# Pre-norm graph stack: neighbour quantiles, neighbour mean, adjacency-biased attention, graph convolution

A Trainium2 kernel in Tile, and a series of changes to it. Each change is traced through the code, then its result is given.

For each pair of batches, `first` normalises `x` and ranks every feature column by a sorting network on VectorE; for each batch it builds per-bucket counts and words with TensorE so that `picks` can select six order statistics per node. `rest` then runs the neighbour mean, the attention with `adj` as a score term, and the last graph convolution, adding each into `xr`. `together` traces `first` of one batch and `rest` of the batch before it in alternation, so the two halves share the engines. PSUM tiles come from one pool `ps`: tag `pa` serves `first`, tag `pb` serves `rest`, and `acc` sums the groups of `picks`. Tile derives the semaphores from the tile accesses, and the `bufs` count of each tag decides how many tiles may be live.

## The inputs

The reference program's inputs, by name, type and shape:

~~~text
x: float32 [16, 1024, 64]
adj: float32 [16, 1024, 1024]
nodemask: bool [16, 1024]
L0_gnn_W1: float32 [64, 128]
L0_gnn_b1: float32 [128]
L0_gnn_W2: float32 [128, 64]
L0_gnn_b2: float32 [64]
L2_gnn_W_qkv: float32 [1536, 64]
L2_gnn_W_proj: float32 [64, 512]
L2_gnn_b_proj: float32 [64]
L2_gnn_W_gamma: float32 [2, 64]
L2_gnn_b_gamma: float32 [2]
L3_gnn_weight: float32 [64, 64]
L3_gnn_bias: float32 [64]
~~~

## The kernel

This version passes the check below.

~~~python
from contextlib import ExitStack
import concourse.bass as bass
import concourse.tile as tile
from concourse import mybir
from concourse._compat import with_exitstack
from concourse.masks import make_identity
F32 = mybir.dt.float32
BF = mybir.dt.bfloat16
HP = mybir.dt.float16
I32 = mybir.dt.int32
I16 = mybir.dt.int16
U8 = mybir.dt.uint8
AF = mybir.ActivationFunctionType
OP = mybir.AluOpType
AX = mybir.AxisListType
PSUM = bass.MemoryType.PSUM
DRAM = bass.MemoryType.DRAM
P = 128
EPS = 1e-5
T_THRESH = 10
TAUW = (0.25, 0.5, 0.25)
NQ = 6
NBK = 64
BKW = 16
KHI = 65536.0
TOP = 2.0 ** 23
MID = 1600.0
LOW = 2048.0
@with_exitstack
def tile_preln_adj_stack(
    ctx: ExitStack,
    tc: tile.TileContext,
    x: bass.AP,
    adj: bass.AP,
    nodemask: bass.AP,
    W1: bass.AP,
    b1: bass.AP,
    W2: bass.AP,
    b2: bass.AP,
    WqkvT: bass.AP,
    WprojT: bass.AP,
    b_proj: bass.AP,
    WgT: bass.AP,
    b_gamma: bass.AP,
    W3: bass.AP,
    b3: bass.AP,
    out: bass.AP,
):
    nc = tc.nc
    B, N, D = x.shape
    C = N // P
    H = 8
    HD = W1.shape[1]
    NH = N // 512
    NG = D // 8
    SCALE = float(D) ** -0.5
    const = ctx.enter_context(tc.tile_pool(name="const", bufs=1))
    dram = ctx.enter_context(tc.tile_pool(name="dram", bufs=2, space=DRAM))
    ps = ctx.enter_context(tc.tile_pool(name="ps", bufs=1, space=PSUM))
    def a4(name, shape=(P, N), dt=F32):
        return sb.tile(list(shape), dt, tag="a4", bufs=5, name=name)
    def tb(name, shape, dt):
        return sb.tile(list(shape), dt, tag="tb", bufs=6, name=name)
    def a2(name, shape=(P, 512), dt=F32):
        return sb.tile(list(shape), dt, tag="a2", bufs=4, name=name)
    def pa(name, shape=(P, 512), dt=F32):
        return ps.tile(list(shape), dt, tag="pa", bufs=4, name=name)
    def b4(name, shape=(P, N), dt=F32):
        return sb.tile(list(shape), dt, tag="b4", bufs=2, name=name)
    def b2_(name, shape=(P, 512), dt=F32):
        return sb.tile(list(shape), dt, tag="b2", bufs=3, name=name)
    def pb(name, shape=(P, 512), dt=F32):
        return ps.tile(list(shape), dt, tag="pb", bufs=3, name=name)
    def small(name, shape, dt=F32, bufs=3):
        return sb.tile(list(shape), dt, tag="s_" + name, bufs=bufs, name=name)
    scr = ctx.enter_context(ExitStack())
    scrp = scr.enter_context(tc.tile_pool(name="scr", bufs=1))
    def sc(name, shape=(P, P), dt=F32):
        return scrp.tile(list(shape), dt, name=name)
    scr_i = sc("scr_i", (P, 5, P), I32)
    scr_f = sc("scr_f", (P, 3, P))
    identf = const.tile([P, P], F32, name="identf")
    make_identity(nc, identf)
    ident = const.tile([P, P], BF, name="ident")
    nc.vector.tensor_copy(ident, identf)
    identh = const.tile([P, P], HP, name="identh")
    nc.vector.tensor_copy(identh, identf)
    rev_i = sc("rev_i", (P, N), I32)
    nc.gpsimd.iota(rev_i, pattern=[[1, N]], base=0, channel_multiplier=0)
    rev_a = sc("rev_a", (P, N), I32)
    rev_b = sc("rev_b", (P, N), I32)
    nc.vector.memset(rev_a, 0)
    for b_ in range(N.bit_length() - 1):
        up = N.bit_length() - 2 - 2 * b_
        nc.vector.tensor_scalar(
            rev_b, rev_i, 1 << b_, abs(up), op0=OP.bitwise_and,
            op1=OP.logical_shift_left if up >= 0 else OP.logical_shift_right,
        )
        nc.vector.tensor_tensor(rev_a, rev_a, rev_b, OP.bitwise_or)
    rev = sc("rev", (P, N), HP)
    nc.vector.tensor_copy(rev, rev_a)
    rev_d = dram.tile([P, N], HP, name="rev_d")
    nc.sync.dma_start(rev_d, rev)
    not_i = const.tile([P, P], BF, name="not_i")
    nc.vector.tensor_scalar(not_i, identf, -1.0, 1.0, op0=OP.mult, op1=OP.add)
    fmp_i = scr_i[:, 0, :]
    nc.gpsimd.iota(fmp_i, pattern=[[1, P]], base=0, channel_multiplier=-1)
    fmp = scr_f[:, 0, :]
    nc.vector.tensor_copy(fmp, fmp_i)
    dif_k = const.tile([P, P], BF, name="dif_k")
    nc.vector.scalar_tensor_tensor(dif_k, fmp, 2.0, identf, op0=OP.is_equal, op1=OP.subtract)
    nc.vector.tensor_scalar(dif_k, dif_k, KHI, None, op0=OP.mult)
    nc.vector.memset(dif_k[:, 0:2], 0.0)
    less_h = const.tile([P, P], HP, name="less_h")
    nc.vector.tensor_scalar(less_h, identf, -LOW, None, op0=OP.mult)
    prow_i = scr_i[:, 1, :]
    nc.gpsimd.iota(prow_i, pattern=[[0, P]], base=0, channel_multiplier=1)
    fcol_i = scr_i[:, 2, :]
    nc.gpsimd.iota(fcol_i, pattern=[[1, P]], base=0, channel_multiplier=0)
    par_i = scr_i[:, 3, :]
    sel_w = const.tile([P, 2, 2 * BKW], HP, name="sel_w")
    nc.vector.tensor_scalar(par_i, prow_i, 1, None, op0=OP.bitwise_and)
    par = const.tile([P, 2], F32, name="par")
    nc.vector.tensor_copy(par[:, 1:2], par_i[:, 0:1])
    nc.vector.tensor_scalar(par[:, 0:1], par[:, 1:2], -1.0, 1.0, op0=OP.mult, op1=OP.add)
    for c2 in range(2):
        cols = slice(c2 * BKW, (c2 + 1) * BKW)
        for i, w in enumerate((1.0, LOW)):
            nc.vector.tensor_scalar(
                sel_w[:, i, cols], fcol_i[:, :BKW], 0.0, w, op0=OP.mult, op1=OP.add
            )
            nc.vector.tensor_scalar(sel_w[:, i, cols], sel_w[:, i, cols], par[:, c2 : c2 + 1], None, op0=OP.mult)
    def bits_reversed(x, bits, n, name):
        r, u = sc(name + "_r", (P, n), I32), sc(name + "_u", (P, n), I32)
        nc.vector.memset(r, 0)
        for i in range(bits):
            up = bits - 1 - 2 * i
            nc.vector.tensor_scalar(
                u, x, 1 << i, abs(up), op0=OP.bitwise_and,
                op1=OP.logical_shift_left if up >= 0 else OP.logical_shift_right,
            )
            nc.vector.tensor_tensor(r, r, u, OP.bitwise_or)
        return r
    pblk = scr_i[:, 3, :]
    same = scr_f[:, 1, :]
    fblk = scr_i[:, 4, :]
    nc.vector.tensor_scalar(fblk, fcol_i, 4, None, op0=OP.logical_shift_right)
    fpl = sc("fpl", (P, P), I32)
    nc.vector.tensor_scalar(fpl, fcol_i, 15, None, op0=OP.bitwise_and)
    fplr = bits_reversed(fpl, 4, P, "fpl")
    ppl = sc("ppl", (P, P), I32)
    nc.vector.tensor_scalar(ppl, prow_i, 15, None, op0=OP.bitwise_and)
    pplr = bits_reversed(ppl, 4, P, "ppl")
    nc.vector.tensor_scalar(pblk, prow_i, 4, None, op0=OP.logical_shift_right)
    nc.vector.tensor_tensor(same, pblk, fblk, OP.is_equal)
    to30 = const.tile([P, 1], I32, name="to30")
    nc.vector.tensor_scalar(to30, pplr[:, 0:1], -1.0, 30.0, op0=OP.mult, op1=OP.add)
    tri = scr_f[:, 2, :]
    nc.vector.tensor_tensor(tri, pplr, fplr, OP.is_le)
    nc.vector.tensor_tensor(tri, tri, same, OP.mult)
    nc.vector.tensor_scalar(tri, tri, 0.5, None, op0=OP.mult)
    nth = const.tile([P, P], BF, name="nth")
    nc.vector.scalar_tensor_tensor(nth, identf, -32.0, tri, op0=OP.mult, op1=OP.add)
    less_k = const.tile([P, P], BF, name="less_k")
    nc.vector.tensor_scalar(less_k, identf, -1.0 / KHI, None, op0=OP.mult)
    sel_t = const.tile([P, 2, 32], F32, name="sel_t")
    nc.vector.memset(sel_t, 0.0)
    for i in range(2):
        nc.vector.tensor_tensor(sel_t[:, i, 8 * i : 8 * i + 8], pblk[:, 0:8], fcol_i[:, 0:8], OP.is_equal)
    sel_c = const.tile([P, 2 * (D - 8) + 8], F32, name="sel_c")
    nc.vector.memset(sel_c, 0.0)
    nc.vector.tensor_scalar(pblk, prow_i, 7, None, op0=OP.bitwise_and)
    nc.vector.tensor_tensor(sel_c[:, D - 8 : D], pblk[:, 0:8], fcol_i[:, 0:8], OP.is_equal)
    tab_d = const.tile([P, 2, P], F32, name="tab_d")
    fbk = sc("fbk", (P, P), I32)
    nc.vector.tensor_scalar(fbk, fcol_i, 1, None, op0=OP.logical_shift_right)
    pbk = sc("pbk", (P, P), I32)
    nc.vector.tensor_scalar(pbk, prow_i, 63, None, op0=OP.bitwise_and)
    pbkr = bits_reversed(pbk, 6, P, "pbk")
    for e in range(2):
        nc.vector.tensor_tensor(tab_d[:, e, :], fbk, pbkr, OP.is_equal)
    nc.vector.tensor_scalar(pbkr, pbkr, 1.0, None, op0=OP.add)
    fnx = sc("fnx", (P, P))
    nc.vector.tensor_tensor(fnx, fbk, pbkr, OP.is_equal)
    nc.vector.tensor_scalar(pbk, prow_i, 6, None, op0=OP.logical_shift_right)
    for e in range(2):
        nc.vector.tensor_tensor(tab_d[:, e, :], tab_d[:, e, :], fnx, OP.subtract)
        ph_ = sc("ph_", (P, P))
        nc.vector.tensor_scalar(ph_, pbk, float(e), None, op0=OP.is_equal)
        nc.vector.tensor_tensor(tab_d[:, e, :], tab_d[:, e, :], ph_, OP.mult)
    ident2 = const.tile([P, D], F32, name="ident2")
    nc.vector.tensor_tensor(ident2, identf[:, :D], identf[:, D:], OP.add)
    ones = const.tile([P, P], BF, name="ones")
    nc.vector.memset(ones, 1.0)
    iota_b = const.tile([P, NBK, 2], BF, name="iota_b")
    nc.vector.tensor_copy(iota_b.rearrange("p b s -> p (b s)"), fbk)
    one_i = const.tile([P, 1], I32, name="one_i")
    nc.vector.memset(one_i, 1)
    mid_c = const.tile([P, 3], F32, name="mid_c")
    nc.vector.memset(mid_c[:, 0:1], MID)
    nc.vector.memset(mid_c[:, 1:2], MID * LOW)
    nc.vector.memset(mid_c[:, 2:3], -MID)
    sel_q = const.tile([P, NQ, 2 * BKW], BF, name="sel_q")
    for q in range(NQ):
        nc.vector.tensor_scalar(
            sel_q[:, q, :], prow_i[:, : 2 * BKW], float(q), KHI, op0=OP.is_equal, op1=OP.mult
        )
    nc.vector.memset(sel_q[32:33], TOP)
    q_half = const.tile([P, 2], I32, name="q_half")
    nc.vector.tensor_scalar(q_half[:, 0:1], prow_i[:, 0:1], 1, None, op0=OP.logical_shift_right)
    nc.vector.tensor_scalar(q_half[:, 1:2], prow_i[:, 0:1], 1, None, op0=OP.bitwise_and)
    q_tau = const.tile([P, 1], F32, name="q_tau")
    nc.vector.tensor_scalar(q_tau, q_half[:, 0:1], 1.0, None, op0=OP.add)
    q_add = const.tile([P, 1], F32, name="q_add")
    nc.vector.tensor_scalar(q_add, q_half[:, 1:2], 3.0, None, op0=OP.mult)
    nc.vector.memset(q_tau[32:33], 0.0)
    nc.vector.memset(q_add[32:33], 4.0)
    r_tau = const.tile([P, 1], F32, name="r_tau")
    w_one = const.tile([P, 1], F32, name="w_one")
    w_frac = const.tile([P, 1], F32, name="w_frac")
    rq_i = const.tile([P, 3], I32, name="rq_i")
    rq_f = const.tile([P, 3], F32, name="rq_f")
    nc.vector.tensor_scalar(rq_i[:, 0:1], prow_i[:, 0:1], 5, None, op0=OP.logical_shift_right)
    nc.vector.tensor_scalar(
        rq_i[:, 1:2], prow_i[:, 0:1], 3, 3, op0=OP.logical_shift_right, op1=OP.bitwise_and
    )
    nc.vector.tensor_scalar(rq_f[:, 0:1], rq_i[:, 1:2], 4.0, rq_i[:, 0:1], op0=OP.mult, op1=OP.add)
    nc.vector.memset(r_tau, 0.0)
    nc.vector.memset(w_one, 0.0)
    nc.vector.memset(w_frac, 0.0)
    for q in range(NQ):
        wt = TAUW[q // 2]
        for dst, val in (
            (r_tau, q // 2 + 1.0), (w_one, (1 - q % 2) * wt), (w_frac, (2 * (q % 2) - 1) * wt / 4)
        ):
            nc.vector.tensor_scalar(
                rq_f[:, 1:2], rq_f[:, 0:1], float(q), val, op0=OP.is_equal, op1=OP.mult
            )
            nc.vector.tensor_tensor(dst, dst, rq_f[:, 1:2], OP.add)
    at = const.tile([P, C, NBK + 1, 2], BF, name="at")
    nc.vector.memset(at, 0.0)
    w1 = const.tile([P, HD], F32, name="w1")
    for s in range(2):
        nc.sync.dma_start(w1[s * D : (s + 1) * D, :], W1)
    w2 = const.tile([HD, D], F32, name="w2")
    nc.sync.dma_start(w2, W2)
    b1c = const.tile([HD, 1], F32, name="b1c")
    nc.sync.dma_start(b1c, b1.rearrange("(h o) -> h o", o=1))
    wqkv = const.tile([P, 3 * H * D], F32, name="wqkv")
    nc.sync.dma_start(wqkv[:D, :], WqkvT)
    nc.sync.dma_start(wqkv[D:, : H * D], WqkvT[:, : H * D])
    wproj = const.tile([P, 4, 2, D], F32, name="wproj")
    nc.vector.memset(wproj, 0.0)
    for e in range(2):
        rows = slice(e * D, (e + 1) * D)
        nc.sync.dma_start(
            wproj[rows, :, e, :], WprojT.rearrange("(k p) o -> p k o", p=P)[rows]
        )
    wg = const.tile([D, 2], F32, name="wg")
    nc.sync.dma_start(wg, WgT)
    w3 = const.tile([D, D], F32, name="w3")
    nc.sync.dma_start(w3, W3)
    def row(src, n, name):
        t = const.tile([P, n], F32, name=name)
        nc.sync.dma_start(t, src.rearrange("(o n) -> o n", o=1).to_broadcast([P, n]))
        return t
    b2r = row(b2, D, "b2r")
    bpr = row(b_proj, D, "bpr")
    bgr = row(b_gamma, 2, "bgr")
    b3r = row(b3, D, "b3r")
    scr.close()
    sb = ctx.enter_context(tc.tile_pool(name="sb", bufs=1))
    mk_u = a2("mk_u", (B * C, P), U8)
    nc.sync.dma_start(mk_u, nodemask.rearrange("b (c p) -> (b c) p", p=P))
    mk_f = a2("mk_f", (B * C, P))
    nc.vector.tensor_scalar(mk_f, mk_u, 0.0, None, op0=OP.not_equal)
    mk_p = pa("mk_p", (P, B * C))
    nc.tensor.transpose(mk_p, mk_f, identf[: B * C, : B * C])
    mask = const.tile([P, B * C], F32, name="mask")
    nc.vector.tensor_copy(mask, mk_p)
    def bc(ap, shape):
        return ap.to_broadcast(list(shape))
    def act(out_, in_, func=AF.Copy, **kw):
        nc.scalar.activation(out_, in_, func, **kw)
    def norm_relu(xr, h, t2):
        sh = [P, C, D]
        mean = small("mean", [P, C])
        nc.vector.tensor_reduce(mean, xr, AX.X, OP.add)
        nc.vector.tensor_scalar(mean, mean, 1.0 / D, None, op0=OP.mult)
        d = t2("d", (P, C, D))
        nc.vector.tensor_tensor(d, xr, bc(mean[:, :, None], sh), OP.subtract)
        sq = t2("sq", (P, C, D))
        act(sq, d, AF.Square)
        ve = small("ve", [P, C])
        nc.vector.tensor_reduce(ve, sq, AX.X, OP.add)
        nc.vector.tensor_scalar(ve, ve, 1.0 / D, EPS, op0=OP.mult, op1=OP.add)
        sd = small("sd", [P, C])
        act(sd, ve, AF.Sqrt)
        r = small("r", [P, C])
        nc.vector.reciprocal(r, sd)
        e = small("e", [P, C])
        nc.vector.tensor_tensor(e, r, r, OP.mult)
        nc.vector.tensor_tensor(e, e, ve, OP.mult)
        nc.vector.tensor_scalar(e, e, -0.5, 1.5, op0=OP.mult, op1=OP.add)
        nc.vector.tensor_tensor(r, r, e, OP.mult)
        nc.vector.scalar_tensor_tensor(h, d, 0.0, bc(r[:, :, None], sh), op0=OP.max, op1=OP.mult)
    def to_cols(h, hT, rows):
        n = h.shape[2]
        for s in range(NH):
            pt = pb("pt", (n, 4, P))
            for c in range(4):
                nc.tensor.transpose(pt[:, c, :], h[:, 4 * s + c, :], identf)
            nc.scalar.copy(hT[rows, s * 512 : (s + 1) * 512], pt[rows].rearrange("d c p -> d (c p)"))
    def chunk_cols(ad, name):
        aT = sb.tile([P, C, P], F32, tag="bt", bufs=2, name=name)
        for s in range(2):
            pt = pb("pcols", (P, 4, P))
            for c in range(4):
                j = 4 * s + c
                nc.tensor.transpose(pt[:, c, :], ad[:, j * P : (j + 1) * P], identf)
            nc.scalar.copy(aT[:, 4 * s : 4 * s + 4, :], pt)
        return aT
    def adj_rows(b, c):
        ad = sb.tile([P, N], F32, tag="adj", bufs=3, name="ad")
        nc.sync.dma_start(ad, adj[b, c * P : (c + 1) * P, :])
        return ad
    def dilate(b):
        rems = [tb("rem", (P, 2, N), BF) for _ in range(C // 2)]
        valid = sb.tile([P, C, N], BF, tag="valid", bufs=1, name="valid")
        for c in range(C):
            blk = slice(c * P, (c + 1) * P)
            nb = sb.tile([P, N], BF, tag="cw", bufs=9, name="nb")
            nc.vector.tensor_scalar(nb, adj_rows(b, c), 0.0, None, op0=OP.is_gt)
            nc.vector.tensor_tensor(nb[:, blk], nb[:, blk], not_i, OP.mult)
            cum = sb.tile([P, N], HP, tag="cw", bufs=9, name="cumn")
            nc.vector.tensor_tensor_scan(cum, nb, nb, 0.0, OP.add, OP.max)
            m = cum[:, N - 1 : N]
            do = small("do", [P, 1])
            nc.vector.tensor_scalar(
                do, m, float(T_THRESH), mask[:, b * C + c : b * C + c + 1], op0=OP.is_gt, op1=OP.mult
            )
            mi = small("mi", [P, 1], I32)
            nc.vector.tensor_scalar(mi, m, 1.0, None, op0=OP.add)
            nc.vector.tensor_scalar(mi, mi, 1, None, op0=OP.logical_shift_right)
            sk = small("sk", [P, 3])
            nc.vector.tensor_scalar(sk[:, 0:1], mi, 1.0, do, op0=OP.add, op1=OP.mult)
            nc.vector.tensor_scalar(sk[:, 1:2], sk[:, 0:1], -1.5, 1.5, op0=OP.mult, op1=OP.add)
            nc.vector.tensor_scalar(sk[:, 2:3], sk[:, 0:1], 0.5, -0.5, op0=OP.mult, op1=OP.add)
            act(cum, cum, AF.Abs, bias=sk[:, 1:2])
            rem = rems[c // 2][:, c % 2, :]
            nc.vector.tensor_scalar(rem, cum, sk[:, 2:3], None, op0=OP.is_equal)
            nc.vector.tensor_tensor(rem, rem, nb, OP.mult)
            nc.vector.tensor_tensor(nb, nb, rem, OP.subtract)
            nc.vector.tensor_tensor(nb[:, blk], nb[:, blk], ident, OP.add)
            pt = pa("pv", (P, C, P), BF)
            for j in range(C):
                nc.tensor.transpose(pt[:, j, :], nb[:, j * P : (j + 1) * P], ident)
            nc.scalar.copy(valid[:, :, blk], pt)
            yield 8.0
        for j in range(C):
            nc.vector.tensor_tensor(valid[:, j, :], valid[:, j, :], rems[j // 2][:, j % 2, :], OP.is_gt)
        yield valid
    def ranks(V):
        L = N.bit_length() - 1
        F = V
        steps = []
        for l in range(L):
            for k in range(l, -1, -1):
                steps.append((l, k))
        half = N // 2
        def sides(X, l, k):
            st = 1 << (L - 1 - k)
            v = X.rearrange("p (u two s) -> p u two s", two=2, s=st)
            lo, hi = v[:, :, 0, :], v[:, :, 1, :]
            return lo, (hi[:, ::-1, :] if k == l else hi), hi
        def like(X, k):
            return X.rearrange("p (u s) -> p u s", s=1 << (L - 1 - k))
        md = dram.tile([(len(steps) + 1) // 2, P, 2, half], HP, name="md")
        for n, (l, k) in enumerate(steps):
            G = sb.tile([P, N], F32, tag="a4", bufs=5, name="sv")
            lo, hi, _ = sides(F, l, k)
            olo, _, ohi = sides(G, l, k)
            if n % 2 == 0:
                m = sb.tile([P, 2, half], HP, tag="cw", bufs=9, name="sm")
            nc.vector.tensor_tensor(like(m[:, n % 2, :], k), lo, hi, OP.is_gt)
            nc.vector.tensor_tensor(olo, lo, hi, OP.min)
            nc.vector.tensor_tensor(ohi, lo, hi, OP.max)
            if n % 2 == 1 or n == len(steps) - 1:
                nc.sync.dma_start(md[n // 2, :, : n % 2 + 1, :], m[:, : n % 2 + 1, :])
            F = G
            yield 1.6
        vs = dram.tile([P, N], F32, name="vs_d")
        nc.sync.dma_start(vs, F)
        R = sb.tile([P, N], HP, tag="v", bufs=8, name="rev")
        nc.sync.dma_start(R, rev_d)
        last = (len(steps) - 1) // 2
        def fetch(i):
            m = sb.tile([P, 2, half], HP, tag="cw", bufs=9, name="sb")
            w = min(2, len(steps) - 2 * i)
            nc.sync.dma_start(m[:, :w, :], md[i, :, :w, :])
            return m
        back = [fetch(i) for i in range(last, last - 3, -1)]
        for n in range(len(steps) - 1, -1, -1):
            l, k = steps[n]
            if n % 2 == 1 or n == len(steps) - 1:
                m = back.pop(0)
                if n // 2 >= 3:
                    back.append(fetch(n // 2 - 3))
            G = sb.tile([P, N], HP, tag="v", bufs=8, name="sr")
            lo, _, hi = sides(R, l, k)
            olo, ohi, _ = sides(G, l, k)
            d = sb.tile([P, half], HP, tag="d1", bufs=2, name="sd")
            nc.vector.tensor_tensor(like(d, k), hi, lo, OP.subtract)
            nc.vector.tensor_tensor(d, d, m[:, n % 2, :], OP.mult)
            nc.vector.tensor_tensor(olo, lo, like(d, k), OP.add)
            nc.vector.tensor_tensor(ohi, hi, like(d, k), OP.subtract)
            R = G
            yield 1.6
        pt = pa("pr", (P, C, P), HP)
        for j in range(C):
            nc.tensor.transpose(pt[:, j, :], R[:, j * P : (j + 1) * P], identh)
        rs = a2("rs", (P, C, P), HP)
        nc.scalar.copy(rs, pt)
        rk = dram.tile([P, C, P], HP, name="rk_d")
        nc.sync.dma_start(rk, rs)
        yield rk, vs
    def places(rk):
        ri = a2("ri", (P, C, D), I32)
        nc.vector.tensor_copy(ri, rk)
        bi = a2("bi", (P, C, D), I32)
        nc.vector.tensor_scalar(bi, ri, 4, None, op0=OP.logical_shift_right)
        bk = sb.tile([P, C, D], BF, tag="bk", bufs=1, name="bk")
        nc.vector.tensor_copy(bk, bi)
        ti = a2("ti", (P, C, D), I32)
        nc.vector.tensor_scalar(ti, ri, 15, None, op0=OP.bitwise_and)
        tj = a2("tj", (P, C, D), I32)
        nc.vector.tensor_tensor(tj, bc(one_i[:, :, None], [P, C, D]), ti, OP.logical_shift_left)
        pw = sb.tile([P, C, D], BF, tag="pw", bufs=1, name="pw")
        nc.vector.tensor_copy(pw, tj)
        return bk, pw
    def positions(valid):
        m1 = a4("m1", dt=I16)
        for t in range(NH):
            pm = pa("pm")
            for j in range(C):
                nc.tensor.matmul(
                    pm, ones, valid[:, j, t * 512 : (t + 1) * 512], start=j == 0, stop=j == C - 1
                )
            nc.vector.tensor_scalar(m1[:, t * 512 : (t + 1) * 512], pm, -1.0, None, op0=OP.add)
        krow = sb.tile([P, NQ, N], HP, tag="krow", bufs=1, name="krow")
        for ti in range(3):
            for up in range(2):
                n = a4("n", dt=I16)
                nc.vector.tensor_scalar(n, m1, ti + 1.0, 3.0 * up, op0=OP.mult, op1=OP.add)
                nc.vector.tensor_scalar(n, n, 2, None, op0=OP.logical_shift_right)
                nc.scalar.copy(krow[:, 2 * ti + up, :], n)
        n6 = a4("n6", dt=I16)
        nc.vector.tensor_scalar(n6, m1, q_tau, q_add, op0=OP.mult, op1=OP.add)
        nc.vector.tensor_scalar(n6, n6, 2, None, op0=OP.logical_shift_right)
        kq = sb.tile([P, N], HP, tag="kq", bufs=1, name="kq")
        nc.scalar.copy(kq, n6)
        nr = a4("nr", dt=I16)
        nc.vector.tensor_scalar(nr, m1, r_tau, None, op0=OP.mult)
        nc.vector.tensor_scalar(nr, nr, 3, None, op0=OP.bitwise_and)
        coef = sb.tile([P, N], BF, tag="coef", bufs=1, name="coef")
        nc.vector.tensor_scalar(coef, nr, w_frac, w_one, op0=OP.mult, op1=OP.add)
        return krow, kq, coef
    def sorted_table(s, vs):
        rows = slice(s * D, (s + 1) * D)
        u = a4("u", (P, 8, D))
        pt = pa("put", (P, 8, D))
        for q in range(8):
            nc.tensor.transpose(pt[:, q, :], vs[rows, q * P : (q + 1) * P], identf[rows, rows])
        nc.scalar.copy(u, pt)
        df = a4("df", (P, D // 2, 2, 8, 2))
        for e in range(2):
            pd = pa("pd", (P, 8, D // 2, 2))
            nc.tensor.matmul(pd, tab_d[:, e, :], u, start=True, stop=True)
            for c2 in range(2):
                nc.vector.tensor_scalar(
                    df[:, :, c2, :, e], pd[:, :, :, c2].rearrange("p q c -> p c q"),
                    par[:, c2 : c2 + 1], None, op0=OP.mult,
                )
        tab = sb.tile([P, 3, D // 2, 2 * BKW], BF, tag="tab", bufs=1, name="tab")
        df = df.rearrange("p c s q e -> p (c s q e)")
        for i in range(3):
            part = tab[:, i].rearrange("p c k -> p (c k)")
            nc.vector.tensor_copy(part, df)
            if i < 2:
                nc.vector.tensor_tensor(df, df, part, OP.subtract)
        return tab
    def pair_weights(c0, bk, pw):
        sh = [P, C, NBK, 2]
        ib = bc(iota_b[:, None, :, :], sh)
        b_ = bc(bk[:, :, None, c0 : c0 + 2], sh)
        cw = sb.tile(sh, BF, tag="cw", bufs=9, name="cw")
        nc.vector.tensor_tensor(cw, ib, b_, OP.is_gt)
        eq = a2("eq", sh, BF)
        nc.vector.tensor_tensor(eq, ib, b_, OP.is_equal)
        nc.vector.tensor_tensor(at[:, :, 1:, :], eq, bc(pw[:, :, None, c0 : c0 + 2], sh), OP.mult)
        dw = sb.tile(sh, BF, tag="cw", bufs=9, name="dw")
        nc.vector.tensor_tensor(dw, at[:, :, 1:, :], at[:, :, :NBK, :], OP.subtract)
        return cw, dw
    def group(g, t, bk, pw, valid, weights):
        hs = slice(t * 512, (t + 1) * 512)
        cum = tb("cum", (P, 4, 512), HP)
        c1 = tb("c1", (P, 4, 512), HP)
        c0 = tb("c0", (P, 4, 512), HP)
        yield cum, c1, c0
        def low_part(pp, pw_, hi):
            nc.tensor.matmul(pw_, less_h, hi, start=False, stop=True, skip_group_check=True)
            act(c0[:, pp, :], pw_, AF.Identity, bias=mid_c[:, 1:2])
        late = None
        for pp in range(4):
            if t == 0:
                weights[pp] = pair_weights(8 * g + 2 * pp, bk, pw)
            cw, dw = (w.rearrange("p c b s -> p c (b s)") for w in weights[pp])
            pc = pa("pc")
            for j in range(C):
                nc.tensor.matmul(pc, cw[:, j, :], valid[:, j, hs], start=j == 0, stop=j == C - 1)
            nc.scalar.copy(cum[:, pp, :], pc)
            if late is not None:
                low_part(*late)
            pw_ = pa("pword")
            for j in range(C):
                nc.tensor.matmul(pw_, dw[:, j, :], valid[:, j, hs], start=j == 0, stop=False, skip_group_check=True)
            nc.tensor.matmul(pw_, dif_k, cum[:, pp, :], start=False, stop=False, skip_group_check=True)
            hi = sb.tile([P, 512], HP, tag="d1", bufs=2, name="hi")
            act(hi, pw_, AF.Identity, bias=mid_c[:, 0:1], scale=1.0 / LOW)
            act(c1[:, pp, :], hi, AF.Identity, bias=mid_c[:, 2:3])
            late = (pp, pw_, hi)
            yield None
        low_part(*late)
        yield None
    def picks(bk, pw, valid, tab, krow, kq, coef, acc):
        weights = {}
        steps = [(g, t, q) for g in range(NG) for t in range(NH) for q in range(NQ)]
        tables = {}
        def make(g, t):
            gen = group(g, t, bk, pw, valid, weights)
            tables[g, t] = next(gen)
            return gen
        coming = make(0, 0)
        for _ in coming:
            yield 4.0
        coming = iter(())
        state = {}
        vs_of = {}
        def compare(n):
            g, t, q = steps[n]
            hs = slice(t * 512, (t + 1) * 512)
            cum, c1, c0 = tables[g, t]
            le = a4("le", (P, 4, 512), HP)
            nc.vector.tensor_tensor(
                le, cum, bc(krow[:, q : q + 1, hs], [P, 4, 512]), OP.is_le
            )
            wb = a4("wb", (P, 4, 512), HP)
            nc.vector.tensor_tensor(wb, le, c1, OP.mult)
            wa = a4("wa", (P, 4, 512), HP)
            nc.vector.tensor_tensor(wa, le, c0, OP.mult)
            val = pa("val")
            for i in range(3):
                for pp in range(4):
                    nc.tensor.matmul(
                        val[32 * pp : 32 * pp + 32, :], tab[:, i, 4 * g + pp, :], le[:, pp, :],
                        start=i == 0, stop=i == 2, tile_position=(0, 32 * pp),
                    )
            vs = sb.tile([P, 512], F32, tag="v", bufs=8, name="vs")
            nc.scalar.copy(vs, val)
            prep = pa("prep")
            for i in range(3):
                for pp in range(4):
                    w, r = (
                        (sel_q[:, q, :], kq[:, hs]), (sel_w[:, 1, :], wb[:, pp, :]),
                        (sel_w[:, 0, :], wa[:, pp, :]),
                    )[i]
                    nc.tensor.matmul(
                        prep[32 * pp : 32 * pp + 32, :], w, r, start=i == 0, stop=i == 2,
                        tile_position=(0, 32 * pp),
                    )
            wi = a2("wi")
            nc.scalar.copy(wi, prep)
            state[n] = [wi, vs]
        def bits(n):
            wi, vs = state[n]
            bit = a2("bit", dt=I32)
            nc.vector.tensor_scalar(
                bit, wi.bitcast(I32), to30, 0x40000000, op0=OP.logical_shift_left, op1=OP.bitwise_and
            )
            pz = pa("pz")
            up = lambda x: x.bitcast(BF).rearrange("p (n two) -> p n two", two=2)[:, :, 1]
            nc.tensor.matmul(pz, nth, up(bit), start=True, stop=False)
            nc.tensor.matmul(pz, less_k, up(wi), start=False, stop=True)
            state[n] = [pz, vs]
        def value(n):
            g, t, q = steps[n]
            pz, vs = state.pop(n)
            nc.vector.scalar_tensor_tensor(vs, pz, -191.0, vs, op0=OP.is_equal, op1=OP.mult)
            vs_of[q] = vs
            if q == NQ - 1:
                agg = pa("agg")
                for q_ in range(NQ):
                    h, i = divmod(q_, 4)
                    nc.tensor.matmul(
                        agg[32 * i : 32 * i + 32, :], sel_t[:, h, :], vs_of.pop(q_),
                        start=h == 0, stop=h == 1 or i > 1, tile_position=(0, 32 * i),
                        skip_group_check=True,
                    )
            if q == NQ - 1:
                hs = slice(t * 512, (t + 1) * 512)
                w = a2("w")
                nc.vector.tensor_tensor(w, agg, coef[:, hs], OP.mult)
                nc.tensor.matmul(
                    acc[t * D : (t + 1) * D, :], sel_c[:, D - 8 - 8 * g : 2 * D - 8 - 8 * g], w,
                    start=g == 0, stop=g == NG - 1, tile_position=(0, t * D), skip_group_check=True,
                )
        last = len(steps)
        for n in range(last + 2):
            if n < last:
                compare(n)
                if steps[n][2] == 0 and n + NQ < last:
                    coming = make(*steps[n + NQ][:2])
            if 0 <= n - 1 < last:
                bits(n - 1)
            next(coming, None)
            if 0 <= n - 2:
                value(n - 2)
            yield 6.0
    def ranked(b):
        h = a4("h0", (P, C, 2, D))
        for s in range(2):
            xr = a2("x0", (P, C, D))
            nc.sync.dma_start(xr, x[b + s].rearrange("(c p) d -> p c d", p=P))
            norm_relu(xr, h[:, :, s, :], a2)
        V = a4("sv0")
        for s in range(NH):
            pt = pa("pt0", (P, 4, P))
            for c in range(4):
                nc.tensor.transpose(
                    pt[:, c, :], h[:, 4 * s + c].rearrange("p s d -> p (s d)"), identf
                )
            nc.scalar.copy(V[:, s * 512 : (s + 1) * 512], pt.rearrange("d c p -> d (c p)"))
        hd = dram.tile([P, N], F32, name="h_d")
        nc.sync.dma_start(hd, V)
        yield 10.0
        for r in ranks(V):
            if isinstance(r, float):
                yield r
        yield (hd,) + r
    def layer0(b, h_d, rk_d, vs_d):
        s = b % 2
        rows = slice(s * D, (s + 1) * D)
        for valid in dilate(b):
            if isinstance(valid, float):
                yield valid
        z = sb.tile([P, NH, 512], F32, tag="hT", bufs=1, name="z")
        for t in range(NH):
            nc.sync.dma_start(
                z[(1 - t) * D : (2 - t) * D, t, :], h_d[rows, t * 512 : (t + 1) * 512]
            )
        rk = a2("rk", (P, C, D), HP)
        nc.sync.dma_start(rk, rk_d[:, :, rows])
        vs = a4("vs")
        nc.sync.dma_start(vs[rows, :], vs_d[rows, :])
        bk, pw = places(rk)
        tab = sorted_table(s, vs)
        yield 10.0
        where = positions(valid)
        yield 10.0
        acc = ps.tile([P, 512], F32, tag="acc", bufs=1, name="acc")
        yield from picks(bk, pw, valid, tab, *where, acc)
        xr = sb.tile([P, C, D], F32, tag="xr", bufs=2, name="xr")
        nc.sync.dma_start(xr, x[b].rearrange("(c p) d -> p c d", p=P))
        y = pa("y0", (P, C, D))
        for t in range(NH):
            ph = pa("ph", (HD, 512))
            half = slice(t * D, (t + 1) * D)
            nc.scalar.copy(z[half, t, :], acc[half, :])
            nc.tensor.matmul(ph, w1, z[:, t, :], start=True, stop=True)
            hid = a2("hid", (HD, 512))
            act(hid, ph, AF.Relu, bias=b1c)
            for c in range(4):
                nc.tensor.matmul(
                    y[:, 4 * t + c, :], hid[:, c * P : (c + 1) * P], w2, start=True, stop=True
                )
        o = a2("o0", (P, C, D))
        nc.vector.tensor_tensor(o, y, bc(b2r[:, None, :], [P, C, D]), OP.add)
        nc.vector.tensor_tensor(o, o, bc(mask[:, b * C : (b + 1) * C, None], [P, C, D]), OP.mult)
        nc.vector.tensor_tensor(xr, xr, o, OP.add)
        yield xr
    def weighted(aT, h):
        two = pb("two", (P, P))
        for j in range(C):
            lo = j % 2 * D
            nc.tensor.matmul(
                two[lo : lo + D, :], h[:, j, :], aT[:, j, :], start=j < 2, stop=j >= C - 2,
                tile_position=(0, lo), skip_group_check=True,
            )
        part = small("aoT", [P, P], bufs=2)
        nc.scalar.copy(part, two)
        po = pb("po", (P, D))
        nc.tensor.matmul(po, part, ident2, start=True, stop=True)
        return po
    def layer1(b, xr, adjT_d):
        h = b2_("h1", (P, C, D))
        norm_relu(xr, h, b2_)
        yield 0.5
        for i in range(C):
            ad = adj_rows(b, i)
            rc = small("rc1", [P, 1], bufs=2)
            act(ad, ad, AF.Copy, accum_out=rc)
            nc.vector.tensor_scalar(rc, rc, 1.0, None, op0=OP.add)
            nc.vector.reciprocal(rc, rc)
            aT = chunk_cols(ad, "aT1")
            nc.sync.dma_start(adjT_d[i], aT)
            po = weighted(aT, h)
            o = small("o1", [P, D], bufs=2)
            nc.vector.tensor_tensor(o, po, h[:, i, :], OP.add)
            nc.vector.tensor_scalar(o, o, rc, None, op0=OP.mult)
            ok = small("ok1", [P, D], I32, bufs=2)
            nc.vector.tensor_tensor(ok, o, o, OP.is_equal)
            z = small("z1", [P, D], bufs=1)
            nc.gpsimd.memset(z, 0.0)
            nc.vector.copy_predicated(z, ok, o)
            nc.vector.tensor_tensor(xr[:, i, :], xr[:, i, :], z, OP.add)
            yield 0.3
    def layer2(b, xr):
        h = b4("h2", (P, C, 2, D))
        norm_relu(xr, h[:, :, 0, :], b2_)
        hT = sb.tile([P, N], F32, tag="hT2", bufs=1, name="h2T")
        to_cols(h[:, :, 0, :], hT, slice(0, D))
        pg = pb("pg", (P, C, 2))
        for j in range(C):
            nc.tensor.matmul(pg[:, j, :], hT[:D, j * P : (j + 1) * P], wg, start=True, stop=True)
        gm = small("gm", [P, C, 2])
        nc.vector.tensor_tensor(gm, pg, bc(bgr[:, None, :], [P, C, 2]), OP.add)
        act(gm, gm, AF.Exp)
        g0 = small("g0", [P, C])
        nc.vector.tensor_scalar(g0, gm[:, :, 0], SCALE, None, op0=OP.mult)
        nc.vector.tensor_tensor(h[:, :, 1, :], h[:, :, 0, :], bc(g0[:, :, None], [P, C, D]), OP.mult)
        to_cols(h.rearrange("p c s d -> p c (s d)"), hT, slice(D, P))
        nc.vector.tensor_tensor(xr, xr, bc(bpr[:, None, :], [P, C, D]), OP.add)
        yield 0.7
        HW = H * D
        for pr in range(H // 2):
            kT = sb.tile([P, N], F32, tag="kT", bufs=1, name="kT")
            qT = sb.tile([P, N], F32, tag="qT", bufs=1, name="qT")
            v = sb.tile([P, C, P], F32, tag="v2", bufs=1, name="v2")
            for dst, rows, c0 in ((kT, slice(0, D), HW), (qT, slice(D, P), 0)):
                for t in range(NH):
                    hs = slice(t * 512, (t + 1) * 512)
                    pk = pb("pk")
                    nc.tensor.matmul(
                        pk, wqkv[rows, c0 + pr * P : c0 + (pr + 1) * P], hT[rows, hs],
                        start=True, stop=True,
                    )
                    nc.scalar.copy(dst[:, hs], pk)
            for t in range(NH):
                pv = pb("pv2", (P, 4, P))
                for c in range(4):
                    j = 4 * t + c
                    nc.tensor.matmul(
                        pv[:, c, :], hT[:D, j * P : (j + 1) * P],
                        wqkv[:D, 2 * HW + pr * P : 2 * HW + (pr + 1) * P], start=True, stop=True,
                    )
                nc.scalar.copy(v[:, 4 * t : 4 * t + 4, :], pv)
            yield 0.5
            for i in range(C):
                ad = adj_rows(b, i)
                act(ad, ad, AF.Copy, scale=gm[:, i, 1:2])
                sums = small("sums", [P, 2])
                eTs = []
                ss = [b4("s") for _ in range(2)]
                nms = [None, None]
                for t in range(NH):
                    hs = slice(t * 512, (t + 1) * 512)
                    sps = [pb("sp") for _ in range(2)]
                    for e in range(2):
                        lo = e * D
                        nc.tensor.matmul(
                            sps[e], qT[lo : lo + D, i * P : (i + 1) * P], kT[lo : lo + D, hs],
                            start=True, stop=True,
                        )
                    for e in range(2):
                        nm = small("nm", [P, 1], bufs=6)
                        nc.vector.tensor_tensor_reduce(
                            ss[e][:, hs], sps[e], ad[:, hs], -1.0, 3.0e38 if t == 0 else nms[e],
                            op0=OP.add, op1=OP.min, accum_out=nm,
                        )
                        nms[e] = nm
                for e in range(2):
                    act(ss[e], ss[e], AF.Exp, bias=nms[e], scale=-1.0, accum_out=sums[:, e : e + 1])
                    eTs.append(chunk_cols(ss[e], "eT"))
                ao = pb("ao", (P, P))
                for j in range(C):
                    for e in range(2):
                        lo = e * D
                        nc.tensor.matmul(
                            ao[lo : lo + D, :], v[:, j, lo : lo + D], eTs[e][:, j, :],
                            start=j == 0, stop=j == C - 1, tile_position=(0, lo), skip_group_check=True,
                        )
                rs = small("rs", [P, 2])
                nc.vector.reciprocal(rs, sums)
                aT = small("aoT", [P, P], bufs=2)
                nc.scalar.copy(aT, ao)
                pp = pb("pp", (P, 2, D))
                nc.tensor.matmul(pp, aT, wproj[:, pr], start=True, stop=True)
                for e in range(2):
                    nc.vector.scalar_tensor_tensor(
                        xr[:, i, :], pp[:, e, :], rs[:, e : e + 1], xr[:, i, :], op0=OP.mult, op1=OP.add
                    )
                yield 1.0
    def layer3(b, xr, adjT_d):
        h = b2_("h3", (P, C, D))
        norm_relu(xr, h, b2_)
        hT = sb.tile([P, N], F32, tag="hT2", bufs=1, name="h3T")
        to_cols(h, hT, slice(0, D))
        ph = pb("ph3", (P, C, D))
        for j in range(C):
            nc.tensor.matmul(ph[:, j, :], hT[:D, j * P : (j + 1) * P], w3, start=True, stop=True)
        hid = b2_("hid3", (P, C, D))
        nc.scalar.copy(hid, ph)
        nc.vector.tensor_tensor(xr, xr, bc(b3r[:, None, :], [P, C, D]), OP.add)
        yield 0.5
        for i in range(C):
            aT = sb.tile([P, C, P], F32, tag="bt", bufs=2, name="aT3")
            nc.sync.dma_start(aT, adjT_d[i])
            po = weighted(aT, hid)
            nc.vector.tensor_tensor(xr[:, i, :], xr[:, i, :], po, OP.add)
            yield 0.3
        nc.sync.dma_start(out[b].rearrange("(c p) d -> p c d", p=P), xr)
    done, pairs = {}, {}
    def first(b):
        if b % 2 == 0:
            for r in ranked(b):
                if isinstance(r, float):
                    yield r
            pairs[b // 2] = r
        for r in layer0(b, *pairs[b // 2]):
            if isinstance(r, float):
                yield r
        done[b] = r
    def rest(b):
        xr = done.pop(b)
        adjT_d = dram.tile([C, P, C, P], F32, name="adjT_d")
        yield from layer1(b, xr, adjT_d)
        yield from layer2(b, xr)
        yield from layer3(b, xr, adjT_d)
    def together(one, one_all, two, two_all):
        at_, whole = [0.0, 0.0], (one_all, two_all)
        live = [one, two]
        while live[0] is not None or live[1] is not None:
            i = 0 if live[1] is None or (live[0] is not None and at_[0] <= at_[1]) else 1
            r = next(live[i], None)
            if r is None:
                live[i] = None
            else:
                at_[i] += r / whole[i]
    for b in range(B + 1):
        together(
            first(b) if b < B else iter(()), 880.0 if b % 2 == 0 else 700.0,
            rest(b - 1) if b else iter(()), 41.0,
        )
_INS = [
    "x", "adj", "nodemask", "L0_gnn_W1", "L0_gnn_b1", "L0_gnn_W2", "L0_gnn_b2", "L2_gnn_W_qkv",
    "L2_gnn_W_proj", "L2_gnn_b_proj", "L2_gnn_W_gamma", "L2_gnn_b_gamma", "L3_gnn_weight", "L3_gnn_bias",
]
_TRANSPOSED = ("L2_gnn_W_qkv", "L2_gnn_W_proj", "L2_gnn_W_gamma")
def kernel(**inputs):
    import numpy as _np
    import concourse.bacc as _bacc
    import concourse.tile as _tile
    from concourse import mybir as _mybir
    from concourse.bass_utils import run_bass_kernel_spmd as _run
    nc = _bacc.Bacc("TRN2", target_bir_lowering=False, num_devices=1)
    arrays, args = {}, []
    for name in _INS:
        a = _np.asarray(inputs[name])
        if name in _TRANSPOSED:
            a = a.T
        a = _np.ascontiguousarray(a)
        if a.dtype == _np.bool_:
            a = a.view(_np.uint8)
        arrays[f"in_{name}_dram"] = a
        args.append(nc.dram_tensor(f"in_{name}_dram", a.shape, _mybir.dt.from_np(a.dtype), kind="ExternalInput").ap())
    shape = tuple(inputs["x"].shape)
    args.append(nc.dram_tensor("out_0_dram", shape, _mybir.dt.float32, kind="ExternalOutput").ap())
    with _tile.TileContext(nc) as tc:
        tile_preln_adj_stack(tc, *args)
    r = _run(nc, [arrays], core_ids=[0])
    return r.results[0]["out_0_dram"]
~~~

## The check

Each version is built for the chip and then run in the instruction-level simulator with its race detector on. The run must end, and the outputs must be finite and agree with the reference within bounds. A version can fail by a data race (a PSUM bank conflict among them), a semaphore race, a deadlock, NaN or inf, wrong values, a read of memory that it has not written, or a refusal by the build. The simulator fills memory that was never written with NaN and refuses most reads of bytes that still belong to an earlier tile. Tile gives a tile its slot at its first write; tiles of one tag take their slots in the order in which the code first writes them, while other ready work may be reordered; a deadlock over slots is found when the kernel is built.

## Change 1, to the kernel above

~~~diff
--- before.py
+++ after.py
@@ -70,7 +70,7 @@
     def b2_(name, shape=(P, 512), dt=F32):
         return sb.tile(list(shape), dt, tag="b2", bufs=3, name=name)
     def pb(name, shape=(P, 512), dt=F32):
-        return ps.tile(list(shape), dt, tag="pb", bufs=3, name=name)
+        return ps.tile(list(shape), dt, tag="pb", bufs=2, name=name)
     def small(name, shape, dt=F32, bufs=3):
         return sb.tile(list(shape), dt, tag="s_" + name, bufs=bufs, name=name)
     scr = ctx.enter_context(ExitStack())
@@ -282,6 +282,11 @@
         return ap.to_broadcast(list(shape))
     def act(out_, in_, func=AF.Copy, **kw):
         nc.scalar.activation(out_, in_, func, **kw)
+    def adjoining(made):
+        first = next(made)
+        with tc.issue_after(first.ins), tc.high_priority():
+            for _ in made:
+                pass
     def norm_relu(xr, h, t2):
         sh = [P, C, D]
         mean = small("mean", [P, C])
~~~

The change lowers the `pb` tag from three PSUM slots to two and defines a helper, `adjoining`, that no code calls yet. Two things are to be checked: whether every `pb` tile, the two `sp` tiles of `layer2` included, can get a slot without waiting on a tile written later, and whether the definition of `adjoining` leaves the traced instructions as they were.

Only `rest` writes `pb` tiles. In `to_cols` and `chunk_cols` four transposes fill a tile and `nc.scalar.copy` empties it before the next is written. `two` is copied to `part` before the matmul into `po`, and a vector add reads `po` before the next `two`. `pg`, `pk`, `pv2`, `ph3`, `ao` and `pp` also have all their readers ahead of the next `pb` write.

The `sp` tiles are the one pair held together: both matmuls write before either `tensor_tensor_reduce` reads, which takes two slots of two. At `t == 0` those reads use `ad`, `ss` and the constant `3.0e38`, and they stand ahead of the writes of `t == 1`. Every slot is thus freed by code that comes before the write that needs it. The banks are 4 + 2 + 1 = 7 of eight.

The `def` statement binds a name. `next(made)`, `tc.issue_after` and `tc.high_priority` stand inside its body, and no line calls it, so it adds no instruction and no edge.

Verdict: it passes the check.

Result: the version passed the check.

## Change 2, to the kernel above

~~~diff
--- before.py
+++ after.py
@@ -774,7 +774,7 @@
                 nms = [None, None]
                 for t in range(NH):
                     hs = slice(t * 512, (t + 1) * 512)
-                    sps = [pb("sp") for _ in range(2)]
+                    sps = ps.tile([P, 2, 512], F32, tag="sp", bufs=1, name="sp")
                     for e in range(2):
                         lo = e * D
                         nc.tensor.matmul(
~~~

The change replaces the two `pb` score tiles of `layer2` with one `[P, 2, 512]` PSUM tile under its own tag `sp`, leaving the uses of `sps[e]` as they are. Two things are to be checked: whether the banks of `pa`, `pb`, `acc` and `sp` together fit in PSUM, and whether `sps[e]` names all 128 partitions of one 512-column half in the matmul and in `tensor_tensor_reduce`.

`ps` holds four `pa` slots, three `pb` slots and one `acc` slot, each of 512 fp32 values, which is one 2 KiB bank. The new tile has 2 × 512 × 4 = 4096 bytes per partition, two banks. The sum is 4 + 3 + 1 + 2 = 10 banks, and the Trainium skill's page "PSUM — Partial Sum Buffer" gives eight. The pool is too large.

That fault is not the one met first. Tiles are symbolic while the body is traced, and `ps` has its whole list of tags only when the body has run. A matmul's operand shapes are compared when its call is traced.

`sps` is now one tile of shape [128, 2, 512], no longer a Python list. An integer index takes the leading dimension, so `sps[0]` is [2, 512]. The stationary operand `qT[lo : lo + D, i * P : (i + 1) * P]` is 64 × 128, so the product has 128 output partitions and the destination offers 2. The first score matmul of `layer2` is refused. `tensor_tensor_reduce` carries the same index but is traced after it.

Verdict: the build refuses it.

Result: the version was refused by the build.

~~~text
AssertionError: matmul output partition dimension mismatch: expected 128 (lhsT free dimension), but got 2
  line 860, in tile_preln_adj_stack: together(
  line 854, in together: r = next(live[i], None)
  line 847, in rest: yield from layer2(b, xr)
  line 780, in layer2: nc.tensor.matmul(
~~~

## Change 3, to the kernel above

~~~diff
--- before.py
+++ after.py
@@ -70,7 +70,7 @@
     def b2_(name, shape=(P, 512), dt=F32):
         return sb.tile(list(shape), dt, tag="b2", bufs=3, name=name)
     def pb(name, shape=(P, 512), dt=F32):
-        return ps.tile(list(shape), dt, tag="pb", bufs=3, name=name)
+        return ps.tile(list(shape), dt, tag="pb", bufs=2, name=name)
     def small(name, shape, dt=F32, bufs=3):
         return sb.tile(list(shape), dt, tag="s_" + name, bufs=bufs, name=name)
     scr = ctx.enter_context(ExitStack())
@@ -532,7 +532,7 @@
             yield None
         low_part(*late)
         yield None
-    def picks(bk, pw, valid, tab, krow, kq, coef, acc):
+    def picks(bk, pw, valid, tab, krow, kq, coef, z):
         weights = {}
         steps = [(g, t, q) for g in range(NG) for t in range(NH) for q in range(NQ)]
         tables = {}
@@ -610,10 +610,16 @@
                 hs = slice(t * 512, (t + 1) * 512)
                 w = a2("w")
                 nc.vector.tensor_tensor(w, agg, coef[:, hs], OP.mult)
+                half = slice(t * D, (t + 1) * D)
+                acc = pa("acc")
                 nc.tensor.matmul(
-                    acc[t * D : (t + 1) * D, :], sel_c[:, D - 8 - 8 * g : 2 * D - 8 - 8 * g], w,
-                    start=g == 0, stop=g == NG - 1, tile_position=(0, t * D), skip_group_check=True,
+                    acc[half, :], sel_c[:, D - 8 - 8 * g : 2 * D - 8 - 8 * g], w,
+                    start=True, stop=True, tile_position=(0, t * D), skip_group_check=True,
                 )
+                if g == 0:
+                    nc.vector.tensor_copy(z[half, t, :], acc[half, :])
+                else:
+                    nc.vector.tensor_tensor(z[half, t, :], z[half, t, :], acc[half, :], OP.add)
         last = len(steps)
         for n in range(last + 2):
             if n < last:
@@ -667,15 +673,12 @@
         yield 10.0
         where = positions(valid)
         yield 10.0
-        acc = ps.tile([P, 512], F32, tag="acc", bufs=1, name="acc")
-        yield from picks(bk, pw, valid, tab, *where, acc)
+        yield from picks(bk, pw, valid, tab, *where, z)
         xr = sb.tile([P, C, D], F32, tag="xr", bufs=2, name="xr")
         nc.sync.dma_start(xr, x[b].rearrange("(c p) d -> p c d", p=P))
         y = pa("y0", (P, C, D))
         for t in range(NH):
             ph = pa("ph", (HD, 512))
-            half = slice(t * D, (t + 1) * D)
-            nc.scalar.copy(z[half, t, :], acc[half, :])
             nc.tensor.matmul(ph, w1, z[:, t, :], start=True, stop=True)
             hid = a2("hid", (HD, 512))
             act(hid, ph, AF.Relu, bias=b1c)
@@ -774,17 +777,17 @@
                 nms = [None, None]
                 for t in range(NH):
                     hs = slice(t * 512, (t + 1) * 512)
-                    sps = [pb("sp") for _ in range(2)]
+                    sps = ps.tile([P, 2, 512], F32, tag="sp", bufs=1, name="sp")
                     for e in range(2):
                         lo = e * D
                         nc.tensor.matmul(
-                            sps[e], qT[lo : lo + D, i * P : (i + 1) * P], kT[lo : lo + D, hs],
+                            sps[:, e, :], qT[lo : lo + D, i * P : (i + 1) * P], kT[lo : lo + D, hs],
                             start=True, stop=True,
                         )
                     for e in range(2):
                         nm = small("nm", [P, 1], bufs=6)
                         nc.vector.tensor_tensor_reduce(
-                            ss[e][:, hs], sps[e], ad[:, hs], -1.0, 3.0e38 if t == 0 else nms[e],
+                            ss[e][:, hs], sps[:, e, :], ad[:, hs], -1.0, 3.0e38 if t == 0 else nms[e],
                             op0=OP.add, op1=OP.min, accum_out=nm,
                         )
                         nms[e] = nm
~~~

The change sums the group results into `z` in SBUF through short-lived `pa` tiles instead of one PSUM tile, cuts `pb` to two slots, and puts both score halves in one `sp` tile. Two things are to be checked: whether `z[half, t, :]` is set at `g == 0` and touches no rows loaded from `h_d`, and whether `agg`, `acc` and the other `pa` tiles always find a slot.

The loads from `h_d` fill `z[(1 - t) * D : (2 - t) * D, t, :]`: rows 64–127 at `t == 0`, rows 0–63 at `t == 1`. `half` is the other 64 rows each time. In `steps` the loop over `g` is outermost, so both values of `t` pass `g == 0`, where `tensor_copy` sets the half, before any add reads it. Each `acc` matmul has `start=True` and writes all 64 rows that are read. `sel_c` places group `g` in rows 8g to 8g+7 and zeros elsewhere, so the adds lose nothing.

Four `pa`, two `pb` and two `sp` banks make eight. `val` and `prep` are copied out at once. The most tiles held together in code order are the `pz` of two steps, the late `pword` and `pc`: four of four. `pc` is copied and `low_part` empties the late `pword` before the new one is written. `value` reads the older `pz` before `agg`, and `w` reads `agg` before `acc`. The `sp` tile of `t == 1` follows both reads of `t == 0`. No write needs a slot that later code frees.

Verdict: it passes the check.

Result: the version passed the check.

## Change 4, on top of change 3

~~~diff
--- before.py
+++ after.py
@@ -70,7 +70,7 @@
     def b2_(name, shape=(P, 512), dt=F32):
         return sb.tile(list(shape), dt, tag="b2", bufs=3, name=name)
     def pb(name, shape=(P, 512), dt=F32):
-        return ps.tile(list(shape), dt, tag="pb", bufs=2, name=name)
+        return ps.tile(list(shape), dt, tag="pb", bufs=3, name=name)
     def small(name, shape, dt=F32, bufs=3):
         return sb.tile(list(shape), dt, tag="s_" + name, bufs=bufs, name=name)
     scr = ctx.enter_context(ExitStack())
~~~

The change raises the `pb` tag from two PSUM slots to three and leaves every other pool and tag alone. Two things are to be checked: whether the `sp` tile keeps both of its score halves in separate banks, and whether four `pa` slots, three `pb` slots and the `sp` tile together fit in the eight banks of PSUM.

The `sp` tile has shape [128, 2, 512] in fp32. Its free size is 2 × 512 × 4 = 4096 bytes, and `sps[:, e, :]` covers bytes 0–2047 for `e == 0` and 2048–4095 for `e == 1`. PSUM tiles are padded to whole banks of 2 KiB, so each half is one full bank and each score matmul of 512 columns stays inside its own. This place holds.

The other `ps` tags use one bank per slot: the default `(P, 512)` fp32 tile is 2048 bytes, and `(P, C, P)` in two-byte types is 8 × 128 × 2 = 2048 bytes. Four `pa` slots take 8 KiB. Three `pb` slots take 6 KiB. The one `sp` slot takes 4 KiB. The sum is 18 KiB, nine banks.

The Trainium skill's page "PSUM — Partial Sum Buffer" gives 16 KiB per partition, eight banks. No other tag is left in the pool that could give one back: `acc` is a `pa` tile in the version it starts from. The pool is one bank too large, so it cannot be laid out, and the build refuses it.

Verdict: the build refuses it.

Result: the version was refused by the build.

~~~text
ValueError: Not enough space for pool "ps" with 18 kb per partition, max_allocated=0 in MemoryType.PSUM. There was 8 banks left
  Pool allocated at kernel.py:59
  line 892, in kernel: tile_preln_adj_stack(tc, *args)
~~~

## Change 5, on top of change 3

~~~diff
--- before.py
+++ after.py
@@ -64,7 +64,9 @@
     def a2(name, shape=(P, 512), dt=F32):
         return sb.tile(list(shape), dt, tag="a2", bufs=4, name=name)
     def pa(name, shape=(P, 512), dt=F32):
-        return ps.tile(list(shape), dt, tag="pa", bufs=4, name=name)
+        return ps.tile(list(shape), dt, tag="pa", bufs=2, name=name)
+    def pc_(name, shape=(P, 512), dt=F32):
+        return ps.tile(list(shape), dt, tag="pc", bufs=2, name=name)
     def b4(name, shape=(P, N), dt=F32):
         return sb.tile(list(shape), dt, tag="b4", bufs=2, name=name)
     def b2_(name, shape=(P, 512), dt=F32):
@@ -282,6 +284,11 @@
         return ap.to_broadcast(list(shape))
     def act(out_, in_, func=AF.Copy, **kw):
         nc.scalar.activation(out_, in_, func, **kw)
+    def adjoining(made):
+        first = next(made)
+        with tc.issue_after(first.ins), tc.high_priority():
+            for _ in made:
+                pass
     def norm_relu(xr, h, t2):
         sh = [P, C, D]
         mean = small("mean", [P, C])
@@ -315,9 +322,10 @@
         aT = sb.tile([P, C, P], F32, tag="bt", bufs=2, name=name)
         for s in range(2):
             pt = pb("pcols", (P, 4, P))
-            for c in range(4):
-                j = 4 * s + c
-                nc.tensor.transpose(pt[:, c, :], ad[:, j * P : (j + 1) * P], identf)
+            adjoining(
+                nc.tensor.transpose(pt[:, c, :], ad[:, (4 * s + c) * P : (4 * s + c + 1) * P], identf)
+                for c in range(4)
+            )
             nc.scalar.copy(aT[:, 4 * s : 4 * s + 4, :], pt)
         return aT
     def adj_rows(b, c):
@@ -515,15 +523,21 @@
             if t == 0:
                 weights[pp] = pair_weights(8 * g + 2 * pp, bk, pw)
             cw, dw = (w.rearrange("p c b s -> p c (b s)") for w in weights[pp])
-            pc = pa("pc")
-            for j in range(C):
+            pc = pc_("pc")
+            adjoining(
                 nc.tensor.matmul(pc, cw[:, j, :], valid[:, j, hs], start=j == 0, stop=j == C - 1)
+                for j in range(C)
+            )
             nc.scalar.copy(cum[:, pp, :], pc)
             if late is not None:
                 low_part(*late)
-            pw_ = pa("pword")
-            for j in range(C):
-                nc.tensor.matmul(pw_, dw[:, j, :], valid[:, j, hs], start=j == 0, stop=False, skip_group_check=True)
+            pw_ = pc_("pword")
+            adjoining(
+                nc.tensor.matmul(
+                    pw_, dw[:, j, :], valid[:, j, hs], start=j == 0, stop=False, skip_group_check=True
+                )
+                for j in range(C)
+            )
             nc.tensor.matmul(pw_, dif_k, cum[:, pp, :], start=False, stop=False, skip_group_check=True)
             hi = sb.tile([P, 512], HP, tag="d1", bufs=2, name="hi")
             act(hi, pw_, AF.Identity, bias=mid_c[:, 0:1], scale=1.0 / LOW)
@@ -599,13 +613,14 @@
             vs_of[q] = vs
             if q == NQ - 1:
                 agg = pa("agg")
-                for q_ in range(NQ):
-                    h, i = divmod(q_, 4)
+                adjoining(
                     nc.tensor.matmul(
-                        agg[32 * i : 32 * i + 32, :], sel_t[:, h, :], vs_of.pop(q_),
-                        start=h == 0, stop=h == 1 or i > 1, tile_position=(0, 32 * i),
+                        agg[32 * (q_ % 4) : 32 * (q_ % 4) + 32, :], sel_t[:, q_ // 4, :], vs_of[q_],
+                        start=q_ < 4, stop=q_ > 1, tile_position=(0, 32 * (q_ % 4)),
                         skip_group_check=True,
                     )
+                    for q_ in range(NQ)
+                )
             if q == NQ - 1:
                 hs = slice(t * 512, (t + 1) * 512)
                 w = a2("w")
@@ -693,12 +708,13 @@
         yield xr
     def weighted(aT, h):
         two = pb("two", (P, P))
-        for j in range(C):
-            lo = j % 2 * D
+        adjoining(
             nc.tensor.matmul(
-                two[lo : lo + D, :], h[:, j, :], aT[:, j, :], start=j < 2, stop=j >= C - 2,
-                tile_position=(0, lo), skip_group_check=True,
-            )
+                two[j % 2 * D : j % 2 * D + D, :], h[:, j, :], aT[:, j, :], start=j < 2,
+                stop=j >= C - 2, tile_position=(0, j % 2 * D), skip_group_check=True,
+            )
+            for j in range(C)
+        )
         part = small("aoT", [P, P], bufs=2)
         nc.scalar.copy(part, two)
         po = pb("po", (P, D))
@@ -778,12 +794,13 @@
                 for t in range(NH):
                     hs = slice(t * 512, (t + 1) * 512)
                     sps = ps.tile([P, 2, 512], F32, tag="sp", bufs=1, name="sp")
-                    for e in range(2):
-                        lo = e * D
+                    adjoining(
                         nc.tensor.matmul(
-                            sps[:, e, :], qT[lo : lo + D, i * P : (i + 1) * P], kT[lo : lo + D, hs],
-                            start=True, stop=True,
+                            sps[:, e, :], qT[e * D : (e + 1) * D, i * P : (i + 1) * P],
+                            kT[e * D : (e + 1) * D, hs], start=True, stop=True,
                         )
+                        for e in range(2)
+                    )
                     for e in range(2):
                         nm = small("nm", [P, 1], bufs=6)
                         nc.vector.tensor_tensor_reduce(
@@ -795,13 +812,13 @@
                     act(ss[e], ss[e], AF.Exp, bias=nms[e], scale=-1.0, accum_out=sums[:, e : e + 1])
                     eTs.append(chunk_cols(ss[e], "eT"))
                 ao = pb("ao", (P, P))
-                for j in range(C):
-                    for e in range(2):
-                        lo = e * D
-                        nc.tensor.matmul(
-                            ao[lo : lo + D, :], v[:, j, lo : lo + D], eTs[e][:, j, :],
-                            start=j == 0, stop=j == C - 1, tile_position=(0, lo), skip_group_check=True,
-                        )
+                adjoining(
+                    nc.tensor.matmul(
+                        ao[e * D : (e + 1) * D, :], v[:, j, e * D : (e + 1) * D], eTs[e][:, j, :],
+                        start=j == 0, stop=j == C - 1, tile_position=(0, e * D), skip_group_check=True,
+                    )
+                    for j in range(C) for e in range(2)
+                )
                 rs = small("rs", [P, 2])
                 nc.vector.reciprocal(rs, sums)
                 aT = small("aoT", [P, P], bufs=2)
~~~

The change splits the four `pa` slots into two for `pa` and two for a new `pc` tag, and issues several matmul and transpose runs through a new helper, `adjoining`. Two things are to be checked: whether two slots per tag suffice while `pz` and `pword` are held across steps, and whether the rewritten generators keep each matmul's operands, order and `start`/`stop` flags.

`pz` and `pword` now stand under different tags. Iteration `n` of `picks` begins with the `pz` of step n-2 in one `pa` slot. `val` takes the other until its copy to `vs`, then `prep` until its copy to `wi`, then the `pz` of step n-1. `value(n - 2)` reads the older `pz` before `agg` is written, `w` reads `agg` before `acc` is written, and `z` takes `acc`. In `group`, the late `pword` and `pc` fill the two `pc` slots; the copy to `cum` and `low_part` empty both before the next `pword`. `y0` and `ph` need two. The banks are 2 + 2 + 2 + 2 = 8.

Each generator is used up inside its `adjoining` call, so its names keep their values. `next(made)` traces the first matmul and the loop traces the rest in generator order. `q_ < 4` equals `h == 0`; `h == 1 or i > 1` is true for 2, 3, 4 and 5, as is `q_ > 1`. `vs_of` is no longer popped, but `value` overwrites all six entries before the next `agg`. `ao` keeps `j` outside and `e` inside, and `e * D` equals `lo`.

Verdict: it passes the check.

Result: the version passed the check.

## Change 6, on top of change 5

~~~diff
--- before.py
+++ after.py
@@ -531,13 +531,9 @@
             nc.scalar.copy(cum[:, pp, :], pc)
             if late is not None:
                 low_part(*late)
-            pw_ = pc_("pword")
-            adjoining(
-                nc.tensor.matmul(
-                    pw_, dw[:, j, :], valid[:, j, hs], start=j == 0, stop=False, skip_group_check=True
-                )
-                for j in range(C)
-            )
+            pw_ = pa("pword")
+            for j in range(C):
+                nc.tensor.matmul(pw_, dw[:, j, :], valid[:, j, hs], start=j == 0, stop=False, skip_group_check=True)
             nc.tensor.matmul(pw_, dif_k, cum[:, pp, :], start=False, stop=False, skip_group_check=True)
             hi = sb.tile([P, 512], HP, tag="d1", bufs=2, name="hi")
             act(hi, pw_, AF.Identity, bias=mid_c[:, 0:1], scale=1.0 / LOW)
~~~

The change moves `pword` from the `pc` tag to the two-slot `pa` tag and issues its eight matmuls in a plain loop instead of through `adjoining`. Two things are to be checked: whether `val`, `prep`, `pz`, `agg` and `acc` can still get `pa` slots while `pword` waits for `low_part`, and whether the `pword` sum stays intact when other matmuls come between its own.

Two `pa` slots now serve `val`, `prep`, `pz`, `pword`, `agg` and `acc`. When `compare(n)` reaches `val`, the `pz` of step n-2 and the late `pword` hold both. That `pz` has one reader, a `scalar_tensor_tensor` needing only `pz` and `vs`. `low_part` needs `less_h`, `hi` and a `c0` slot; the six `tb` slots hold two groups, and the group before them has its last readers in earlier steps. None of this needs a `pa` tile first written later, so it is ready work that may precede `val`. `val` then leaves through `vs` (eight slots for at most eight live), `prep` through `wi`, `agg` through `w` and `acc` through `z`. No circle closes.

`pword` fills one bank. The Trainium skill's page "PSUM — Partial Sum Buffer" says a first matmul clears bits only in its own bank. Only `j == 0` starts a group there, and matmuls that come between write other slots, hence other banks. Tile orders the accesses to the one tile, `dif_k` and `less_h` add with `start=False`, and the slot stays held until the `act` into `c0`.

Verdict: it passes the check.

Result: the version passed the check.
